# A change to a kernel

A Trainium2 kernel in Tile for eight cores. Each change is traced through the code before it is run; then its result is given, and at the end why.

## The inputs

From the reference program:

~~~python
kernel_name = 'mk_flamingo_gated_d1_seqx_r8_923132'
~~~

The reference program's inputs, by name, type and shape, before any split over the cores:

~~~text
x: bfloat16 [32, 64, 512]
ctx_4096: bfloat16 [32, 64, 512]
mask_1x1xSxS2_ff0: bfloat16 [1, 1, 64, 64]
g_xattn: bfloat16 [1]
g_ffn: bfloat16 [1]
L0_xattn_Wq: bfloat16 [4096, 512]
L0_xattn_Wk: bfloat16 [1024, 512]
L0_xattn_Wv: bfloat16 [1024, 512]
L0_xattn_Wo: bfloat16 [512, 4096]
L0_xattn_q_norm_w: bfloat16 [128]
L0_xattn_k_norm_w: bfloat16 [128]
L0_ffn_gate_w: bfloat16 [16, 512]
L0_ffn_w_gate_up: bfloat16 [16, 256, 512]
L0_ffn_w_down: bfloat16 [16, 512, 128]
L0_ffn_shared_w_gate_up: bfloat16 [1024, 512]
L0_ffn_shared_w_down: bfloat16 [512, 512]
~~~

## The kernel

This version passes the check below.

~~~python
from concourse import mybir
from concourse.masks import make_identity
import concourse.bass as bass
BF = mybir.dt.bfloat16
F32 = mybir.dt.float32
FH = mybir.dt.float16
ALU = mybir.AluOpType
ACT = mybir.ActivationFunctionType
AX = mybir.AxisListType
PSUM = bass.MemoryType.PSUM
def input_shard_spec():
    C = ("core_a", "core_b", "hbm")
    return {
        "x": (C, None, None),
        "ctx_4096": (C, None, None),
        "L0_xattn_Wq": (C, None),
        "L0_xattn_Wo": (None, C),
        "L0_ffn_w_gate_up": (C, None, None),
        "L0_ffn_w_down": (C, None, None),
        "L0_ffn_shared_w_gate_up": (C, None),
        "L0_ffn_shared_w_down": (C, None),
    }
def kernel(tc, ins, outs):
    nc = tc.nc
    out = outs[0]
    x, ctx = ins["x"], ins["ctx_4096"]
    Wq, Wk, Wv, Wo = (ins["L0_xattn_" + n] for n in ("Wq", "Wk", "Wv", "Wo"))
    GU, DN = ins["L0_ffn_w_gate_up"], ins["L0_ffn_w_down"]
    SGU, SD, GW = ins["L0_ffn_shared_w_gate_up"], ins["L0_ffn_shared_w_down"], ins["L0_ffn_gate_w"]
    mask = ins["mask_1x1xSxS2_ff0"]
    groups = [list(range(8))]
    NG = 8
    with (
        tc.sbuf_pool(name="per", bufs=1) as per,
        tc.sbuf_pool(name="wk", bufs=2) as wk,
        tc.tile_pool(name="psA", bufs=2, space=PSUM) as psA,
        tc.tile_pool(name="psB", bufs=1, space=PSUM) as psB,
    ):
        early_cm = tc.sbuf_pool(name="early", bufs=1)
        early = early_cm.__enter__()
        ctx_n = early.tile([128, 2, 512], BF, name="ctx_n")
        x_n = per.tile([128, 2, 512], BF, name="x_n")
        wq_n = early.tile([128, 4, 512], BF, name="wq_n")
        wk_n = early.tile([128, 8, 512], BF, name="wk_n")
        wv_n = early.tile([128, 8, 512], BF, name="wv_n")
        wo_n = early.tile([128, 4, 512], BF, name="wo_n")
        gu_n = early.tile([128, 4, 512], BF, name="gu_n")
        dn_n = early.tile([128, 2, 4, 128], BF, name="dn_n")
        sgu_n = early.tile([128, 512], BF, name="sgu_n")
        sd_n = early.tile([64, 512], BF, name="sd_n")
        gw_n = early.tile([16, 512], BF, name="gw_n")
        maskt = per.tile([128, 64], BF, name="maskt")
        nw = per.tile([128, 2], BF, name="nw")
        gts = per.tile([128, 2], BF, name="gts")
        ctx_r = ctx[:, :, :].rearrange("(t b) s d -> (b s) t d", b=2)
        x_r = x[:, :, :].rearrange("(t b) s d -> (b s) t d", b=2)
        wk_r = Wk[:, :].rearrange("(a p) f -> p a f", p=128)
        wv_r = Wv[:, :].rearrange("(a p) f -> p a f", p=128)
        nc.sync.dma_start(out=ctx_n[:], in_=ctx_r)
        nc.scalar.dma_start(out=wk_n[:, 0:4, :], in_=wk_r[:, 0:4, :])
        nc.sync.dma_start(out=wq_n[:], in_=Wq[:, :].rearrange("(a p) f -> p a f", p=128))
        nc.scalar.dma_start(out=wk_n[:, 4:8, :], in_=wk_r[:, 4:8, :])
        nc.sync.dma_start(out=x_n[:], in_=x_r)
        nc.sync.dma_start(out=wv_n[:, 0:4, :], in_=wv_r[:, 0:4, :])
        nc.sync.dma_start(out=wv_n[:, 4:8, :], in_=wv_r[:, 4:8, :])
        mask2 = mask[:, :, :, :].rearrange("a b q k -> (a b q) k")
        nc.sync.dma_start(out=maskt[0:64, :], in_=mask2)
        nc.sync.dma_start(out=maskt[64:128, :], in_=mask2)
        nc.sync.dma_start(out=wo_n[:], in_=Wo[:, :].rearrange("(a p) f -> p a f", p=128))
        nc.sync.dma_start(out=gu_n[:], in_=GU[:, :, :].rearrange("e (a p) f -> p (e a) f", p=128))
        nc.sync.dma_start(out=dn_n[:], in_=DN[:, :, :].rearrange("e (a p) f -> p e a f", p=128))
        nc.sync.dma_start(out=sgu_n[:], in_=SGU[:, :])
        nc.sync.dma_start(out=sd_n[:], in_=SD[:, :])
        nc.sync.dma_start(out=gw_n[:], in_=GW[:, :])
        with nc.allow_non_contiguous_dma(reason="tiny"):
            nc.sync.dma_start(out=nw[:, 0:1], in_=ins["L0_xattn_q_norm_w"][:].unsqueeze(1))
            nc.sync.dma_start(out=nw[:, 1:2], in_=ins["L0_xattn_k_norm_w"][:].unsqueeze(1))
            nc.sync.dma_start(out=gts[:, 0:1], in_=ins["g_xattn"][:].unsqueeze(0).broadcast_to([128, 1]))
            nc.sync.dma_start(out=gts[:, 1:2], in_=ins["g_ffn"][:].unsqueeze(0).broadcast_to([128, 1]))
        ident = per.tile([128, 128], BF, name="ident")
        make_identity(nc, ident[:])
        identh = per.tile([128, 128], FH, name="identh")
        nc.vector.tensor_copy(out=identh[:], in_=ident[:])
        ones1 = per.tile([128, 1], BF, name="ones1")
        nc.vector.memset(ones1[:], 1.0)
        mhalf = per.tile([128, 8], F32, name="mhalf")
        nc.vector.memset(mhalf[:], -0.5)
        sel = per.tile([16, 16, 128], FH, name="sel")
        nc.vector.tensor_copy(out=sel[:], in_=ident[0:16, 0:16].unsqueeze(2).broadcast_to([16, 16, 128]))
        iota = per.tile([128, 16], F32, name="iota")
        nc.gpsimd.iota(iota[:], [[1, 16]], base=0, channel_multiplier=0, allow_small_or_imprecise_dtypes=True)
        ptz = []
        for i in range(2):
            z = per.tile([128, 2, 4, 128], FH, name=f"ptz{i}")
            nc.gpsimd.memset(z[:], 0.0)
            ptz.append(z)
        flip = [0]
        rot = [0]
        def big(shape, dt, name):
            rot[0] = (rot[0] + 1) % 5
            if rot[0] < 2:
                return psA.tile(shape, dt, name=name, tag="big")
            return psB.tile(shape, dt, name=name, tag=("op", "sp", "pt")[rot[0] - 2])
        def evac(out_ap, in_ap, eng=None):
            if eng is None:
                flip[0] ^= 1
                eng = "v" if flip[0] else "s"
            if eng == "v":
                nc.vector.tensor_copy(out=out_ap, in_=in_ap)
            else:
                nc.scalar.copy(out=out_ap, in_=in_ap)
        def trans(dst, src, nblk, n=128, p=128, tag="tr"):
            pass
        def transpose_rows(nat, T, na, rows=128, eng=None, dt=BF):
            idn = ident if dt == BF else identh
            step = max(1, min(na, 2))
            for a0 in range(0, na, step):
                ps = big([128, step, 4, rows], dt, "ps_tr")
                for a in range(step):
                    for kb in range(4):
                        nc.tensor.transpose(ps[:, a, kb, :], nat(a0 + a)[:, kb * 128:(kb + 1) * 128], idn[0:rows, 0:rows])
                evac(T[:, :, a0 * rows:(a0 + step) * rows].rearrange("p k (a f) -> p a k f", f=rows), ps[:], eng)
        wq_t = early.tile([128, 4, 512], BF, name="wq_t")
        wo_t = early.tile([128, 4, 512], BF, name="wo_t")
        gu_t = per.tile([128, 4, 512], BF, name="gu_t")
        m_t = per.tile([128, 1792], BF, name="m_t")
        wq_all = per.tile([128, 8, 4, 512], BF, name="wq_all")
        wo_all = per.tile([128, 8, 4, 512], BF, name="wo_all")
        wkT = early.tile([128, 4, 1024], BF, name="wkT")
        wvT = early.tile([128, 4, 1024], BF, name="wvT")
        ctxT = early.tile([128, 4, 256], BF, name="ctxT")
        xT = per.tile([128, 4, 256], FH, name="xT")
        gT = per.tile([128, 4, 16], BF, name="gT")
        transpose_rows(lambda a: ctx_n[:, a, :], ctxT, 2)
        transpose_rows(lambda a: wk_n[:, a, :], wkT[:, :, 0:512], 4)
        transpose_rows(lambda a: wq_n[:, a, :], wq_t, 4)
        def gather(cc, dst, src, sem):
            return cc.remote_dma_broadcast_einops(dst, src, remote_sem=sem, repeat="R p f -> S p R f")
        def prep_wo():
            for h0 in range(0, 4, 2):
                ps = big([128, 2, 4, 128], BF, "ps_wo")
                for h in range(2):
                    for a in range(4):
                        nc.tensor.transpose(ps[:, h, a, :], wo_n[:, a, (h0 + h) * 128:(h0 + h + 1) * 128], ident[:])
                evac(wo_t[:, h0:h0 + 2, :], ps[:].rearrange("p h a f -> p h (a f)"))
        with tc.collective(replica_groups=groups, shared_outs=[wq_all[:], wo_all[:]], sems=2) as cc:
            inc0 = gather(cc, wq_all[:].rearrange("p r k f -> p r (k f)"), wq_t[:].rearrange("p k f -> p (k f)"), cc.sems[0])
            prep_wo()
            inc1 = gather(cc, wo_all[:].rearrange("p r k f -> p r (k f)"), wo_t[:].rearrange("p k f -> p (k f)"), cc.sems[1])
            cc.wait_inc(cc.sems[0], inc0, acquire=[wq_all[:]])
            cc.wait_inc(cc.sems[1], inc1, acquire=[wo_all[:]])
        def prep_ffn():
            transpose_rows(lambda a: gu_n[:, a, :], gu_t, 4)
            transpose_rows(lambda a: sgu_n[:], m_t[:, 0:512].rearrange("p (k f) -> p k f", k=4), 1)
            ps = big([128, 4, 64], BF, "ps_sd")
            for kb in range(4):
                nc.tensor.transpose(ps[:, kb, :], sd_n[:, kb * 128:(kb + 1) * 128], ident[0:64, 0:64])
            evac(m_t[:, 512:768].rearrange("p (k f) -> p k f", k=4), ps[:])
            ps = big([128, 8, 128], BF, "ps_dn")
            for e in range(2):
                for a in range(4):
                    nc.tensor.transpose(ps[:, e * 4 + a, :], dn_n[:, e, a, :], ident[:])
            evac(m_t[:, 768:1792].rearrange("p (a f) -> p a f", a=8), ps[:])
        ps = big([128, 4, 16], BF, "ps_g")
        for kb in range(4):
            nc.tensor.transpose(ps[:, kb, :], gw_n[:, kb * 128:(kb + 1) * 128], ident[0:16, 0:16])
        evac(gT[:], ps[:])
        def layernorm(src, dst, lo=None):
            st = wk.tile([128, 6], F32, name="st")
            mv = wk.tile([128, 2], F32, name="mv")
            rs = wk.tile([128, 1], F32, name="rs")
            nc.vector.bn_stats(out=st[:], in_=src)
            nc.vector.bn_aggr(out=mv[:], in_=st[:])
            nc.vector.tensor_scalar(out=rs[:], in0=mv[:, 1:2], scalar1=1e-5, scalar2=None, op0=ALU.add)
            nc.gpsimd.tensor_tensor(out=rs[:], in0=rs[:], in1=mhalf[:, 0:1], op=ALU.pow)
            nc.vector.tensor_scalar(out=dst, in0=src, scalar1=mv[:, 0:1], scalar2=rs[:], op0=ALU.subtract, op1=ALU.mult)
            if lo is not None:
                f = wk.tile([128, 512], F32, name="lnf")
                nc.vector.tensor_scalar(out=f[:], in0=src, scalar1=mv[:, 0:1], scalar2=rs[:], op0=ALU.subtract, op1=ALU.mult)
                nc.gpsimd.tensor_tensor(out=lo, in0=f[:], in1=dst, op=ALU.subtract)
        xh = per.tile([128, 2, 512], FH, name="xh")
        for t in range(2):
            layernorm(x_n[:, t, :], xh[:, t, :])
        transpose_rows(lambda a: xh[:, a, :], xT, 2, dt=FH)
        wqk = per.tile([128, 1], F32, name="wqk")
        nc.vector.tensor_tensor(out=wqk[:], in0=nw[:, 0:1], in1=nw[:, 1:2], op=ALU.mult)
        kT = per.tile([128, 8, 256], FH, name="kT")
        v_sb = per.tile([128, 2, 1024], FH, name="v_sb")
        kh = early.tile([128, 2, 1024], FH, name="kh")
        ksq = early.tile([128, 2, 1024], F32, name="ksq")
        kss = early.tile([128, 2, 8], F32, name="kss")
        krs = early.tile([128, 2, 8], F32, name="krs")
        for half in range(2):
            if half == 1:
                transpose_rows(lambda a: wk_n[:, 4 + a, :], wkT[:, :, 512:1024], 4)
            for t in range(2):
                hs = slice(half * 512, half * 512 + 512)
                kp = big([128, 512], F32, "kp")
                for kb in range(4):
                    nc.tensor.matmul(kp[:], ctxT[:, kb, t * 128:(t + 1) * 128], wkT[:, kb, hs], start=kb == 0, stop=kb == 3)
                nc.scalar.activation(out=ksq[:, t, hs], in_=kp[:], func=ACT.Square)
                gs = slice(half * 4, half * 4 + 4)
                nc.vector.tensor_reduce(out=kss[:, t, gs], in_=ksq[:, t, hs].rearrange("p (g f) -> p g f", f=128), axis=AX.X, op=ALU.add)
                nc.vector.tensor_scalar(out=krs[:, t, gs], in0=kss[:, t, gs], scalar1=1.0 / 128, scalar2=1e-5, op0=ALU.mult, op1=ALU.add)
                nc.gpsimd.tensor_tensor(out=krs[:, t, gs], in0=krs[:, t, gs], in1=mhalf[:, 0:4], op=ALU.pow)
                nc.vector.tensor_tensor(
                    out=kh[:, t, hs].rearrange("p (g f) -> p g f", f=128),
                    in0=kp[:].rearrange("p (g f) -> p g f", f=128),
                    in1=krs[:, t, gs].unsqueeze(2).broadcast_to([128, 4, 128]), op=ALU.mult)
                ps = big([128, 4, 128], FH, "ps_k")
                for g in range(4):
                    nc.tensor.transpose(ps[:, g, :], kh[:, t, (half * 4 + g) * 128:(half * 4 + g + 1) * 128], identh[:])
                nc.vector.tensor_scalar(out=kT[:, gs, t * 128:(t + 1) * 128], in0=ps[:], scalar1=wqk[:], scalar2=None, op0=ALU.mult)
        transpose_rows(lambda a: wv_n[:, a, :], wvT, 8)
        for half in range(2):
            for t in range(2):
                hs = slice(half * 512, half * 512 + 512)
                vp = big([128, 512], F32, "vp")
                for kb in range(4):
                    nc.tensor.matmul(vp[:], ctxT[:, kb, t * 128:(t + 1) * 128], wvT[:, kb, hs], start=kb == 0, stop=kb == 3)
                evac(v_sb[:, t, hs], vp[:])
        prep_ffn()
        early_cm.__exit__(None, None, None)
        late_cm = tc.tile_pool(name="late", bufs=1, reuse_waits="tile")
        late = late_cm.__enter__()
        gu_all = late.tile([128, 8, 4, 512], BF, name="gu_all")
        m_all = late.tile([128, 8, 1792], BF, name="m_all")
        with tc.collective(replica_groups=groups, shared_outs=[gu_all[:], m_all[:]], sems=2, stream="ffn") as cc:
            inc2 = gather(cc, gu_all[:].rearrange("p r k f -> p r (k f)"), gu_t[:].rearrange("p k f -> p (k f)"), cc.sems[0])
            inc3 = gather(cc, m_all[:], m_t[:], cc.sems[1])
            cc.wait_inc(cc.sems[0], inc2, acquire=[gu_all[:]])
            cc.wait_inc(cc.sems[1], inc3, acquire=[m_all[:]])
        oT = per.tile([128, 32, 256], FH, name="oT")
        at = [psB.tile([128, 512], F32, name=f"at{t}", tag=f"acc{t}") for t in range(2)]
        for g in range(NG):
            q_sb = wk.tile([128, 4, 4, 64], FH, name="q_sb")
            q2 = wk.tile([128, 4, 4, 64], BF, name="q2")
            for hp in range(2):
                qp = psA.tile([128, 2, 256], F32, name="qp", tag="big")
                for j in range(2):
                    h = hp * 2 + j
                    for kb in range(4):
                        nc.tensor.matmul(qp[:, j, :], wq_all[:, g, kb, h * 128:(h + 1) * 128], xT[:, kb, :], start=kb == 0, stop=kb == 3)
                qv = qp[:].rearrange("p j (b s) -> p j b s", s=64)
                (nc.scalar.copy if hp else nc.vector.tensor_copy)(out=q_sb[:, :, hp * 2:hp * 2 + 2, :].rearrange("p b j s -> p j b s"), in_=qv)
                nc.scalar.activation(out=q2[:, :, hp * 2:hp * 2 + 2, :].rearrange("p b j s -> p j b s"), in_=qv, func=ACT.Square)
            ssq = psB.tile([128, 8], F32, name="ssq", tag="ssq")
            sp = psB.tile([128, 8, 64], F32, name="sp", tag="sp")
            for hp in range(2):
                for b in range(4):
                    i = hp * 4 + b
                    nc.tensor.matmul(ssq[:, i:i + 1], q2[:, b, hp * 2:hp * 2 + 2, :].rearrange("p j s -> p (j s)"), ones1[:], start=True, stop=True)
            for hp in range(2):
                for b in range(4):
                    i = hp * 4 + b
                    nc.tensor.matmul(sp[:, i, :], q_sb[:, b, hp * 2:hp * 2 + 2, :].rearrange("p j s -> p (j s)"), kT[:, g, b * 64:(b + 1) * 64], start=True, stop=True)
            rq = wk.tile([128, 8], F32, name="rq")
            nc.vector.tensor_scalar(out=rq[:], in0=ssq[:], scalar1=128e-5, scalar2=None, op0=ALU.add)
            nc.gpsimd.tensor_tensor(out=rq[:], in0=rq[:], in1=mhalf[:], op=ALU.pow)
            t1 = wk.tile([128, 8, 64], F32, name="t1")
            nc.vector.tensor_tensor(out=t1[:], in0=sp[:], in1=rq[:].unsqueeze(2).broadcast_to([128, 8, 64]), op=ALU.mult)
            nc.gpsimd.tensor_tensor(out=t1[:], in0=t1[:], in1=maskt[:].unsqueeze(1).broadcast_to([128, 8, 64]), op=ALU.add)
            nm = wk.tile([128, 8], F32, name="nm")
            nc.vector.tensor_reduce(out=nm[:], in_=t1[:], axis=AX.X, op=ALU.max)
            ex = wk.tile([128, 8, 64], FH, name="ex")
            nc.gpsimd.tensor_tensor(out=t1[:], in0=t1[:], in1=nm[:].unsqueeze(2).broadcast_to([128, 8, 64]), op=ALU.subtract)
            nc.scalar.activation(out=ex[:], in_=t1[:], func=ACT.Exp)
            sm = wk.tile([128, 8], F32, name="sm")
            nc.vector.tensor_reduce(out=sm[:], in_=ex[:], axis=AX.X, op=ALU.add)
            nc.vector.reciprocal(out=sm[:], in_=sm[:])
            pr = wk.tile([128, 2, 4, 64], FH, name="pr")
            nc.vector.tensor_tensor(out=pr[:].rearrange("p h b k -> p (h b) k"), in0=ex[:], in1=sm[:].unsqueeze(2).broadcast_to([128, 8, 64]), op=ALU.mult)
            pt = psB.tile([128, 2, 2, 128], FH, name="pt", tag="pt")
            for t in range(2):
                for hp in range(2):
                    nc.tensor.transpose(pt[:, t, hp, :], pr[:, hp, 2 * t:2 * t + 2, :].rearrange("p b k -> p (b k)"), identh[:])
            z = ptz[g % 2]
            for half in range(2):
                pp = slice(half * 64, half * 64 + 64)
                (nc.vector.tensor_copy if half else nc.scalar.copy)(
                    out=z[pp, :, :, pp],
                    in_=pt[pp].rearrange("p t hp (j s) -> p t (hp j) s", s=64))
            for t in range(2):
                op_ = psB.tile([128, 4, 128], F32, name="op_", tag="op")
                nc.tensor.matmul(op_[:].rearrange("p h s -> p (h s)"), v_sb[:, t, g * 128:(g + 1) * 128], z[:, t, :, :].rearrange("p h s -> p (h s)"), start=True, stop=True)
                nc.scalar.copy(out=oT[:, g * 4:g * 4 + 4, t * 128:(t + 1) * 128], in_=op_[:])
            for t in range(2):
                for h in range(4):
                    hd = g * 4 + h
                    nc.tensor.matmul(at[t][:], oT[:, hd, t * 128:(t + 1) * 128], wo_all[:, g, h, :], start=hd == 0, stop=hd == 31)
        tg = per.tile([128, 2], F32, name="tg")
        nc.scalar.activation(out=tg[:], in_=gts[:], func=ACT.Tanh)
        x1 = late.tile([128, 2, 512], F32, name="x1")
        x2h = late.tile([128, 2, 512], FH, name="x2h")
        x2T = late.tile([128, 4, 256], FH, name="x2T")
        x2l = late.tile([128, 2, 512], FH, name="x2l")
        x2lT = late.tile([128, 4, 256], FH, name="x2lT")
        cT = late.tile([16, 256], FH, name="cT")
        for t in range(2):
            nc.vector.scalar_tensor_tensor(out=x1[:, t, :], in0=at[t][:], scalar=tg[:, 0:1], in1=x_n[:, t, :], op0=ALU.mult, op1=ALU.add)
            layernorm(x1[:, t, :], x2h[:, t, :], x2l[:, t, :])
            ps = big([128, 4, 128], FH, "ps_x2")
            for kb in range(4):
                nc.tensor.transpose(ps[:, kb, :], x2h[:, t, kb * 128:(kb + 1) * 128], identh[:])
            evac(x2T[:, :, t * 128:(t + 1) * 128], ps[:])
        for t in range(2):
            ps = big([128, 4, 128], FH, "ps_x2")
            for kb in range(4):
                nc.tensor.transpose(ps[:, kb, :], x2l[:, t, kb * 128:(kb + 1) * 128], identh[:])
            evac(x2lT[:, :, t * 128:(t + 1) * 128], ps[:])
            lp = psB.tile([128, 16], F32, name="lp", tag="ssq")
            for part in range(2):
                for kb in range(4):
                    nc.tensor.matmul(lp[:], (x2T, x2lT)[part][:, kb, t * 128:(t + 1) * 128], gT[:, kb, :], start=part + kb == 0, stop=part + kb == 4)
            lg = wk.tile([128, 16], F32, name="lg")
            nc.vector.tensor_copy(out=lg[:], in_=lp[:])
            mx = wk.tile([128, 8], F32, name="mx")
            ix = wk.tile([128, 8], mybir.dt.uint32, name="ix")
            ixf = wk.tile([128, 2], F32, name="ixf")
            nc.vector.max(out=mx[:], in_=lg[:])
            nc.vector.max_index(out=ix[:], in_max=mx[:], in_values=lg[:])
            nc.vector.tensor_copy(out=ixf[:], in_=ix[:, 0:2])
            dd = wk.tile([128, 1], F32, name="dd")
            nc.vector.tensor_tensor(out=dd[:], in0=mx[:, 0:1], in1=mx[:, 1:2], op=ALU.subtract)
            nc.scalar.activation(out=dd[:], in_=dd[:], func=ACT.Tanh, scale=0.5)
            w12 = wk.tile([128, 2], F32, name="w12")
            nc.vector.tensor_scalar(out=w12[:, 0:1], in0=dd[:], scalar1=0.5, scalar2=0.5, op0=ALU.mult, op1=ALU.add)
            nc.vector.tensor_scalar(out=w12[:, 1:2], in0=dd[:], scalar1=-0.5, scalar2=0.5, op0=ALU.mult, op1=ALU.add)
            c1 = wk.tile([128, 16], F32, name="c1")
            c2 = wk.tile([128, 16], F32, name="c2")
            cb = wk.tile([128, 16], FH, name="cb")
            nc.vector.tensor_scalar(out=c1[:], in0=iota[:], scalar1=ixf[:, 0:1], scalar2=w12[:, 0:1], op0=ALU.is_equal, op1=ALU.mult)
            nc.vector.tensor_scalar(out=c2[:], in0=iota[:], scalar1=ixf[:, 1:2], scalar2=w12[:, 1:2], op0=ALU.is_equal, op1=ALU.mult)
            nc.vector.tensor_tensor(out=cb[:], in0=c1[:], in1=c2[:], op=ALU.add)
            cp = psB.tile([16, 128], FH, name="cp", tag="ssq")
            nc.tensor.transpose(cp[:], cb[:], identh[:])
            nc.vector.tensor_copy(out=cT[:, t * 128:(t + 1) * 128], in_=cp[:])
        yp = [psB.tile([128, 512], F32, name=f"yp{t}", tag=f"acc{t}") for t in range(2)]
        wq_flat = wq_all[:].rearrange("p r k f -> p (r k f)")
        acts = wq_flat[:, 8192:8192 + 5120].rearrange("p (i t) -> p i t", t=256)
        for i in range(20):
            gp = big([128, 2, 256], F32, "gp")
            for j in range(2):
                for kb in range(4):
                    if i < 4:
                        w = m_all[:, j * 4 + i, kb * 128:(kb + 1) * 128]
                    else:
                        r, el = (i - 4) // 2, (i - 4) % 2
                        o = el * 256 + j * 128
                        w = gu_all[:, r, kb, o:o + 128]
                    nc.tensor.matmul(gp[:, j, :], w, x2T[:, kb, :], start=kb == 0, stop=kb == 3)
            sg = wk.tile([128, 256], BF, name="sg")
            nc.scalar.activation(out=sg[:], in_=gp[:, 0, :], func=ACT.Silu)
            if i < 4:
                nc.vector.tensor_tensor(out=acts[:, i, :], in0=gp[:, 1, :], in1=sg[:], op=ALU.mult)
            else:
                e = i - 4
                if e % 2 == 0:
                    cbp = big([128, 2, 256], F32, "cbp")
                    for ee in range(2):
                        nc.tensor.matmul(cbp[:, ee, :], sel[:, e + ee, :], cT[:], start=True, stop=True)
                tm = wk.tile([128, 256], BF, name="tm")
                nc.vector.tensor_tensor(out=tm[:], in0=gp[:, 1, :], in1=sg[:], op=ALU.mult)
                nc.vector.tensor_tensor(out=acts[:, i, :], in0=cbp[:, e % 2, :], in1=tm[:], op=ALU.mult)
        y_bf = wq_flat[:, 13312:14336].rearrange("p (t f) -> p t f", t=2)
        y_all = [wq_flat[:, t * 4096:(t + 1) * 4096].rearrange("p (r f) -> p r f", r=8) for t in range(2)]
        out_r = out[:, :, :].rearrange("(r t b) s d -> t (b s) r d", t=2, b=2)
        with tc.collective(replica_groups=groups, shared_outs=[y_all[0], y_all[1]], sems=2, stream="out") as cc:
            for t in range(2):
                for i in range(20):
                    if i < 4:
                        w = m_all[:, :, 512 + i * 64:512 + (i + 1) * 64]
                        o = yp[t][:].rearrange("p (r f) -> p r f", r=8)
                    else:
                        r, el = (i - 4) // 2, (i - 4) % 2
                        w = m_all[:, r, 768 + el * 512:768 + (el + 1) * 512]
                        o = yp[t][:]
                    nc.tensor.matmul(o, acts[:, i, t * 128:(t + 1) * 128], w, start=i == 0, stop=i == 19)
                nc.vector.scalar_tensor_tensor(out=y_bf[:, t, :], in0=yp[t][:], scalar=tg[:, 1:2], in1=x1[:, t, :], op0=ALU.mult, op1=ALU.add)
                inc = cc.remote_dma_broadcast_einops(y_all[t], y_bf[:, t, :], remote_sem=cc.sems[t], repeat="R p f -> S p R f")
                cc.wait_inc(cc.sems[t], inc, acquire=[y_all[t]])
                nc.sync.dma_start(out=out_r[t], in_=y_all[t])
        late_cm.__exit__(None, None, None)
~~~

## The check

Each version is built for the chip and then run in the instruction-level simulator with its race detector on. The run must end, and the outputs must be finite and agree with the reference within bounds. A version can fail by a data race, a semaphore race, a deadlock, NaN or inf, wrong values, a read of memory that it has not written, or a refusal by the build. The simulator fills memory that was never written with NaN and refuses most reads of bytes that still belong to an earlier tile. Tile gives a tile its slot at its first write; tiles of one tag take their slots in the order in which the code first writes them, while other ready work may be reordered; a deadlock over slots is found when the kernel is built.

## Change 1, to the kernel above

~~~diff
--- before.py
+++ after.py
@@ -14,6 +14,7 @@
         "x": (C, None, None),
         "ctx_4096": (C, None, None),
         "L0_xattn_Wq": (C, None),
+        "L0_xattn_Wv": (C, None),
         "L0_xattn_Wo": (None, C),
         "L0_ffn_w_gate_up": (C, None, None),
         "L0_ffn_w_down": (C, None, None),
@@ -42,7 +43,7 @@
         x_n = per.tile([128, 2, 512], BF, name="x_n")
         wq_n = early.tile([128, 4, 512], BF, name="wq_n")
         wk_n = early.tile([128, 8, 512], BF, name="wk_n")
-        wv_n = early.tile([128, 8, 512], BF, name="wv_n")
+        wv_n = early.tile([128, 512], BF, name="wv_n")
         wo_n = early.tile([128, 4, 512], BF, name="wo_n")
         gu_n = early.tile([128, 4, 512], BF, name="gu_n")
         dn_n = early.tile([128, 2, 4, 128], BF, name="dn_n")
@@ -55,28 +56,12 @@
         ctx_r = ctx[:, :, :].rearrange("(t b) s d -> (b s) t d", b=2)
         x_r = x[:, :, :].rearrange("(t b) s d -> (b s) t d", b=2)
         wk_r = Wk[:, :].rearrange("(a p) f -> p a f", p=128)
-        wv_r = Wv[:, :].rearrange("(a p) f -> p a f", p=128)
-        nc.sync.dma_start(out=ctx_n[:], in_=ctx_r)
-        nc.scalar.dma_start(out=wk_n[:, 0:4, :], in_=wk_r[:, 0:4, :])
         nc.sync.dma_start(out=wq_n[:], in_=Wq[:, :].rearrange("(a p) f -> p a f", p=128))
-        nc.scalar.dma_start(out=wk_n[:, 4:8, :], in_=wk_r[:, 4:8, :])
-        nc.sync.dma_start(out=x_n[:], in_=x_r)
-        nc.sync.dma_start(out=wv_n[:, 0:4, :], in_=wv_r[:, 0:4, :])
-        nc.sync.dma_start(out=wv_n[:, 4:8, :], in_=wv_r[:, 4:8, :])
-        mask2 = mask[:, :, :, :].rearrange("a b q k -> (a b q) k")
-        nc.sync.dma_start(out=maskt[0:64, :], in_=mask2)
-        nc.sync.dma_start(out=maskt[64:128, :], in_=mask2)
-        nc.sync.dma_start(out=wo_n[:], in_=Wo[:, :].rearrange("(a p) f -> p a f", p=128))
-        nc.sync.dma_start(out=gu_n[:], in_=GU[:, :, :].rearrange("e (a p) f -> p (e a) f", p=128))
-        nc.sync.dma_start(out=dn_n[:], in_=DN[:, :, :].rearrange("e (a p) f -> p e a f", p=128))
-        nc.sync.dma_start(out=sgu_n[:], in_=SGU[:, :])
-        nc.sync.dma_start(out=sd_n[:], in_=SD[:, :])
-        nc.sync.dma_start(out=gw_n[:], in_=GW[:, :])
-        with nc.allow_non_contiguous_dma(reason="tiny"):
-            nc.sync.dma_start(out=nw[:, 0:1], in_=ins["L0_xattn_q_norm_w"][:].unsqueeze(1))
-            nc.sync.dma_start(out=nw[:, 1:2], in_=ins["L0_xattn_k_norm_w"][:].unsqueeze(1))
-            nc.sync.dma_start(out=gts[:, 0:1], in_=ins["g_xattn"][:].unsqueeze(0).broadcast_to([128, 1]))
-            nc.sync.dma_start(out=gts[:, 1:2], in_=ins["g_ffn"][:].unsqueeze(0).broadcast_to([128, 1]))
+        nc.scalar.dma_start(out=ctx_n[:], in_=ctx_r)
+        nc.sync.dma_start(out=wk_n[:, 0:4, :], in_=wk_r[:, 0:4, :])
+        nc.scalar.dma_start(out=x_n[:], in_=x_r)
+        nc.sync.dma_start(out=wk_n[:, 4:8, :], in_=wk_r[:, 4:8, :])
+        nc.sync.dma_start(out=wv_n[:], in_=Wv[:, :])
         ident = per.tile([128, 128], BF, name="ident")
         make_identity(nc, ident[:])
         identh = per.tile([128, 128], FH, name="identh")
@@ -100,7 +85,8 @@
             rot[0] = (rot[0] + 1) % 5
             if rot[0] < 2:
                 return psA.tile(shape, dt, name=name, tag="big")
-            return psB.tile(shape, dt, name=name, tag=("op", "sp", "pt")[rot[0] - 2])
+            tag = ("op", "sp", "pt")[rot[0] - 2]
+            return psB.tile(shape, dt, name=name, tag=tag, bufs=2 if tag == "op" else 1)
         def evac(out_ap, in_ap, eng=None):
             if eng is None:
                 flip[0] ^= 1
@@ -120,35 +106,76 @@
                     for kb in range(4):
                         nc.tensor.transpose(ps[:, a, kb, :], nat(a0 + a)[:, kb * 128:(kb + 1) * 128], idn[0:rows, 0:rows])
                 evac(T[:, :, a0 * rows:(a0 + step) * rows].rearrange("p k (a f) -> p a k f", f=rows), ps[:], eng)
-        wq_t = early.tile([128, 4, 512], BF, name="wq_t")
-        wo_t = early.tile([128, 4, 512], BF, name="wo_t")
+        wq_t = [early.tile([128, 4, 256], BF, name=f"wq_t{h}") for h in range(2)]
+        wo_t = [early.tile([128, 2, 512], BF, name=f"wo_t{h}") for h in range(2)]
+        wv_t = early.tile([128, 4, 128], BF, name="wv_t")
         gu_t = per.tile([128, 4, 512], BF, name="gu_t")
         m_t = per.tile([128, 1792], BF, name="m_t")
-        wq_all = per.tile([128, 8, 4, 512], BF, name="wq_all")
-        wo_all = per.tile([128, 8, 4, 512], BF, name="wo_all")
+        wq_all = [per.tile([128, 8, 4, 256], BF, name=f"wq_all{h}") for h in range(2)]
+        wo_all = [per.tile([128, 8, 2, 512], BF, name=f"wo_all{h}") for h in range(2)]
         wkT = early.tile([128, 4, 1024], BF, name="wkT")
-        wvT = early.tile([128, 4, 1024], BF, name="wvT")
+        wvT = early.tile([128, 8, 4, 128], BF, name="wvT")
         ctxT = early.tile([128, 4, 256], BF, name="ctxT")
         xT = per.tile([128, 4, 256], FH, name="xT")
         gT = per.tile([128, 4, 16], BF, name="gT")
+        def gather(cc, dst, src, sem):
+            return cc.remote_dma_broadcast_einops(dst, src, remote_sem=sem, repeat="R p f -> S p R f")
+        def prep_wq(h):
+            ps = big([128, 2, 4, 128], BF, "ps_wq")
+            for a in range(2):
+                for kb in range(4):
+                    nc.tensor.transpose(ps[:, a, kb, :], wq_n[:, 2 * h + a, kb * 128:(kb + 1) * 128], ident[:])
+            nc.vector.tensor_copy(out=wq_t[h][:, :, 0:128], in_=ps[:, 0])
+            return nc.scalar.copy(out=wq_t[h][:, :, 128:256], in_=ps[:, 1])
+        def prep_wo(h):
+            ps = big([128, 2, 4, 128], BF, "ps_wo")
+            for j in range(2):
+                for a in range(4):
+                    nc.tensor.transpose(ps[:, j, a, :], wo_n[:, a, (2 * h + j) * 128:(2 * h + j + 1) * 128], ident[:])
+            nc.vector.tensor_copy(out=wo_t[h][:, 0, :], in_=ps[:, 0].rearrange("p a f -> p (a f)"))
+            return nc.scalar.copy(out=wo_t[h][:, 1, :], in_=ps[:, 1].rearrange("p a f -> p (a f)"))
+        def after(load, dep):
+            tc.add_manual_dep(load.ins, dep.ins.name, mybir.DependencyInfo(mybir.DependencyClass.Sync, mybir.DependencyReason.DATA), reason="dma queue order")
+        cc_cm = tc.collective(replica_groups=groups, shared_outs=[wq_all[0][:], wq_all[1][:], wo_all[0][:], wo_all[1][:], wvT[:]], sems=5)
+        cc = cc_cm.__enter__()
+        incs = []
+        def send(i, dst, src):
+            inc = gather(cc, dst, src, cc.sems[i])
+            cc.wait_inc(cc.sems[i], inc, acquire=[dst])
+        prep_wq(0)
+        send(0, wq_all[0][:].rearrange("p r k f -> p r (k f)"), wq_t[0][:].rearrange("p k f -> p (k f)"))
+        gate0 = prep_wq(1)
+        d = nc.sync.dma_start(out=wo_n[:], in_=Wo[:, :].rearrange("(a p) f -> p a f", p=128))
+        after(d, gate0)
+        mask2 = mask[:, :, :, :].rearrange("a b q k -> (a b q) k")
+        for h in range(2):
+            d = nc.sync.dma_start(out=maskt[h * 64:h * 64 + 64, :], in_=mask2)
+            after(d, gate0)
+        with nc.allow_non_contiguous_dma(reason="tiny"):
+            for d in (
+                nc.sync.dma_start(out=nw[:, 0:1], in_=ins["L0_xattn_q_norm_w"][:].unsqueeze(1)),
+                nc.sync.dma_start(out=nw[:, 1:2], in_=ins["L0_xattn_k_norm_w"][:].unsqueeze(1)),
+                nc.sync.dma_start(out=gts[:, 0:1], in_=ins["g_xattn"][:].unsqueeze(0).broadcast_to([128, 1])),
+                nc.sync.dma_start(out=gts[:, 1:2], in_=ins["g_ffn"][:].unsqueeze(0).broadcast_to([128, 1])),
+            ):
+                after(d, gate0)
         transpose_rows(lambda a: ctx_n[:, a, :], ctxT, 2)
         transpose_rows(lambda a: wk_n[:, a, :], wkT[:, :, 0:512], 4)
-        transpose_rows(lambda a: wq_n[:, a, :], wq_t, 4)
-        def gather(cc, dst, src, sem):
-            return cc.remote_dma_broadcast_einops(dst, src, remote_sem=sem, repeat="R p f -> S p R f")
-        def prep_wo():
-            for h0 in range(0, 4, 2):
-                ps = big([128, 2, 4, 128], BF, "ps_wo")
-                for h in range(2):
-                    for a in range(4):
-                        nc.tensor.transpose(ps[:, h, a, :], wo_n[:, a, (h0 + h) * 128:(h0 + h + 1) * 128], ident[:])
-                evac(wo_t[:, h0:h0 + 2, :], ps[:].rearrange("p h a f -> p h (a f)"))
-        with tc.collective(replica_groups=groups, shared_outs=[wq_all[:], wo_all[:]], sems=2) as cc:
-            inc0 = gather(cc, wq_all[:].rearrange("p r k f -> p r (k f)"), wq_t[:].rearrange("p k f -> p (k f)"), cc.sems[0])
-            prep_wo()
-            inc1 = gather(cc, wo_all[:].rearrange("p r k f -> p r (k f)"), wo_t[:].rearrange("p k f -> p (k f)"), cc.sems[1])
-            cc.wait_inc(cc.sems[0], inc0, acquire=[wq_all[:]])
-            cc.wait_inc(cc.sems[1], inc1, acquire=[wo_all[:]])
+        ps = big([128, 4, 128], BF, "ps_wv")
+        for kb in range(4):
+            nc.tensor.transpose(ps[:, kb, :], wv_n[:, kb * 128:(kb + 1) * 128], ident[:])
+        gate1 = nc.scalar.copy(out=wv_t[:], in_=ps[:])
+        send(1, wvT[:].rearrange("p r k f -> p r (k f)"), wv_t[:].rearrange("p k f -> p (k f)"))
+        send(2, wq_all[1][:].rearrange("p r k f -> p r (k f)"), wq_t[1][:].rearrange("p k f -> p (k f)"))
+        def late_loads(gate):
+            for d in (
+                nc.sync.dma_start(out=gu_n[:], in_=GU[:, :, :].rearrange("e (a p) f -> p (e a) f", p=128)),
+                nc.sync.dma_start(out=dn_n[:], in_=DN[:, :, :].rearrange("e (a p) f -> p e a f", p=128)),
+                nc.sync.dma_start(out=sgu_n[:], in_=SGU[:, :]),
+                nc.sync.dma_start(out=sd_n[:], in_=SD[:, :]),
+                nc.sync.dma_start(out=gw_n[:], in_=GW[:, :]),
+            ):
+                after(d, gate)
         def prep_ffn():
             transpose_rows(lambda a: gu_n[:, a, :], gu_t, 4)
             transpose_rows(lambda a: sgu_n[:], m_t[:, 0:512].rearrange("p (k f) -> p k f", k=4), 1)
@@ -161,10 +188,10 @@
                 for a in range(4):
                     nc.tensor.transpose(ps[:, e * 4 + a, :], dn_n[:, e, a, :], ident[:])
             evac(m_t[:, 768:1792].rearrange("p (a f) -> p a f", a=8), ps[:])
-        ps = big([128, 4, 16], BF, "ps_g")
-        for kb in range(4):
-            nc.tensor.transpose(ps[:, kb, :], gw_n[:, kb * 128:(kb + 1) * 128], ident[0:16, 0:16])
-        evac(gT[:], ps[:])
+            ps = big([128, 4, 16], BF, "ps_g")
+            for kb in range(4):
+                nc.tensor.transpose(ps[:, kb, :], gw_n[:, kb * 128:(kb + 1) * 128], ident[0:16, 0:16])
+            evac(gT[:], ps[:])
         def layernorm(src, dst, lo=None):
             st = wk.tile([128, 6], F32, name="st")
             mv = wk.tile([128, 2], F32, name="mv")
@@ -210,84 +237,161 @@
                 ps = big([128, 4, 128], FH, "ps_k")
                 for g in range(4):
                     nc.tensor.transpose(ps[:, g, :], kh[:, t, (half * 4 + g) * 128:(half * 4 + g + 1) * 128], identh[:])
-                nc.vector.tensor_scalar(out=kT[:, gs, t * 128:(t + 1) * 128], in0=ps[:], scalar1=wqk[:], scalar2=None, op0=ALU.mult)
-        transpose_rows(lambda a: wv_n[:, a, :], wvT, 8)
-        for half in range(2):
+                last_k = nc.vector.tensor_scalar(out=kT[:, gs, t * 128:(t + 1) * 128], in0=ps[:], scalar1=wqk[:], scalar2=None, op0=ALU.mult)
+                if half == 0 and t == 0:
+                    late_loads(last_k)
+        def v_proj(half):
             for t in range(2):
                 hs = slice(half * 512, half * 512 + 512)
-                vp = big([128, 512], F32, "vp")
-                for kb in range(4):
-                    nc.tensor.matmul(vp[:], ctxT[:, kb, t * 128:(t + 1) * 128], wvT[:, kb, hs], start=kb == 0, stop=kb == 3)
-                evac(v_sb[:, t, hs], vp[:])
-        prep_ffn()
-        early_cm.__exit__(None, None, None)
-        late_cm = tc.tile_pool(name="late", bufs=1, reuse_waits="tile")
-        late = late_cm.__enter__()
-        gu_all = late.tile([128, 8, 4, 512], BF, name="gu_all")
-        m_all = late.tile([128, 8, 1792], BF, name="m_all")
-        with tc.collective(replica_groups=groups, shared_outs=[gu_all[:], m_all[:]], sems=2, stream="ffn") as cc:
-            inc2 = gather(cc, gu_all[:].rearrange("p r k f -> p r (k f)"), gu_t[:].rearrange("p k f -> p (k f)"), cc.sems[0])
-            inc3 = gather(cc, m_all[:], m_t[:], cc.sems[1])
-            cc.wait_inc(cc.sems[0], inc2, acquire=[gu_all[:]])
-            cc.wait_inc(cc.sems[1], inc3, acquire=[m_all[:]])
+                vp = psB.tile([128, 512], F32, name="vp", tag="op", bufs=2)
+                for kb in range(4):
+                    nc.tensor.matmul(vp[:].rearrange("p (r f) -> p r f", r=4), ctxT[:, kb, t * 128:(t + 1) * 128], wvT[:, half * 4:half * 4 + 4, kb, :], start=kb == 0, stop=kb == 3)
+                evac(v_sb[:, t, hs], vp[:], "vs"[t])
         oT = per.tile([128, 32, 256], FH, name="oT")
-        at = [psB.tile([128, 512], F32, name=f"at{t}", tag=f"acc{t}") for t in range(2)]
-        for g in range(NG):
-            q_sb = wk.tile([128, 4, 4, 64], FH, name="q_sb")
-            q2 = wk.tile([128, 4, 4, 64], BF, name="q2")
-            for hp in range(2):
-                qp = psA.tile([128, 2, 256], F32, name="qp", tag="big")
-                for j in range(2):
-                    h = hp * 2 + j
-                    for kb in range(4):
-                        nc.tensor.matmul(qp[:, j, :], wq_all[:, g, kb, h * 128:(h + 1) * 128], xT[:, kb, :], start=kb == 0, stop=kb == 3)
-                qv = qp[:].rearrange("p j (b s) -> p j b s", s=64)
-                (nc.scalar.copy if hp else nc.vector.tensor_copy)(out=q_sb[:, :, hp * 2:hp * 2 + 2, :].rearrange("p b j s -> p j b s"), in_=qv)
-                nc.scalar.activation(out=q2[:, :, hp * 2:hp * 2 + 2, :].rearrange("p b j s -> p j b s"), in_=qv, func=ACT.Square)
-            ssq = psB.tile([128, 8], F32, name="ssq", tag="ssq")
-            sp = psB.tile([128, 8, 64], F32, name="sp", tag="sp")
+        acc = [psB.tile([128, 512], F32, name=f"at{t}", tag=f"acc{t}") for t in range(2)]
+        st_ = [dict() for _ in range(NG)]
+        def hi(i):
+            return i // 4, 2 * (i % 4)
+        def q_mm(i, hp):
+            half, s0 = hi(i)
+            qp = psA.tile([128, 2, 256], F32, name="qp", tag="big")
+            for j in range(2):
+                for kb in range(4):
+                    nc.tensor.matmul(qp[:, j, :], wq_all[half][:, s0 + hp, kb, j * 128:(j + 1) * 128], xT[:, kb, :], start=kb == 0, stop=kb == 3)
+            st_[i]["qp", hp] = qp
+        def q_ev(i, hp):
+            d = st_[i]
+            if hp == 0:
+                d["q"] = wk.tile([128, 4, 4, 64], FH, name="q_sb")
+                d["q2"] = wk.tile([128, 4, 4, 64], BF, name="q2")
+            qv = d["qp", hp][:].rearrange("p j (b s) -> p j b s", s=64)
+            nc.vector.tensor_copy(out=d["q"][:, :, hp * 2:hp * 2 + 2, :].rearrange("p b j s -> p j b s"), in_=qv)
+            nc.scalar.activation(out=d["q2"][:, :, hp * 2:hp * 2 + 2, :].rearrange("p b j s -> p j b s"), in_=qv, func=ACT.Square)
+        def s_mm(i):
+            d = st_[i]
+            _, s0 = hi(i)
+            d["ssq"] = ssq = psB.tile([128, 8], F32, name="ssq", tag="pt")
+            d["sp"] = sp = psB.tile([128, 8, 64], F32, name="sp", tag="sp")
             for hp in range(2):
                 for b in range(4):
-                    i = hp * 4 + b
-                    nc.tensor.matmul(ssq[:, i:i + 1], q2[:, b, hp * 2:hp * 2 + 2, :].rearrange("p j s -> p (j s)"), ones1[:], start=True, stop=True)
+                    n = hp * 4 + b
+                    nc.tensor.matmul(ssq[:, n:n + 1], d["q2"][:, b, hp * 2:hp * 2 + 2, :].rearrange("p j s -> p (j s)"), ones1[:], start=True, stop=True)
             for hp in range(2):
                 for b in range(4):
-                    i = hp * 4 + b
-                    nc.tensor.matmul(sp[:, i, :], q_sb[:, b, hp * 2:hp * 2 + 2, :].rearrange("p j s -> p (j s)"), kT[:, g, b * 64:(b + 1) * 64], start=True, stop=True)
-            rq = wk.tile([128, 8], F32, name="rq")
-            nc.vector.tensor_scalar(out=rq[:], in0=ssq[:], scalar1=128e-5, scalar2=None, op0=ALU.add)
+                    n = hp * 4 + b
+                    nc.tensor.matmul(sp[:, n, :], d["q"][:, b, hp * 2:hp * 2 + 2, :].rearrange("p j s -> p (j s)"), kT[:, s0 + hp, b * 64:(b + 1) * 64], start=True, stop=True)
+        def c_rq(i):
+            d = st_[i]
+            d["rq"] = rq = wk.tile([128, 8], F32, name="rq")
+            nc.vector.tensor_scalar(out=rq[:], in0=d["ssq"][:], scalar1=128e-5, scalar2=None, op0=ALU.add)
             nc.gpsimd.tensor_tensor(out=rq[:], in0=rq[:], in1=mhalf[:], op=ALU.pow)
-            t1 = wk.tile([128, 8, 64], F32, name="t1")
-            nc.vector.tensor_tensor(out=t1[:], in0=sp[:], in1=rq[:].unsqueeze(2).broadcast_to([128, 8, 64]), op=ALU.mult)
+        def c_t1(i):
+            d = st_[i]
+            d["t1"] = t1 = wk.tile([128, 8, 64], F32, name="t1")
+            nc.vector.tensor_tensor(out=t1[:], in0=d["sp"][:], in1=d["rq"][:].unsqueeze(2).broadcast_to([128, 8, 64]), op=ALU.mult)
             nc.gpsimd.tensor_tensor(out=t1[:], in0=t1[:], in1=maskt[:].unsqueeze(1).broadcast_to([128, 8, 64]), op=ALU.add)
+        def c_max(i):
+            d = st_[i]
+            t1 = d["t1"]
             nm = wk.tile([128, 8], F32, name="nm")
             nc.vector.tensor_reduce(out=nm[:], in_=t1[:], axis=AX.X, op=ALU.max)
-            ex = wk.tile([128, 8, 64], FH, name="ex")
             nc.gpsimd.tensor_tensor(out=t1[:], in0=t1[:], in1=nm[:].unsqueeze(2).broadcast_to([128, 8, 64]), op=ALU.subtract)
-            nc.scalar.activation(out=ex[:], in_=t1[:], func=ACT.Exp)
+        def c_exp(i):
+            d = st_[i]
+            d["ex"] = ex = wk.tile([128, 8, 64], FH, name="ex")
+            nc.scalar.activation(out=ex[:], in_=d["t1"][:], func=ACT.Exp)
+        def c_pr(i):
+            d = st_[i]
+            ex = d["ex"]
             sm = wk.tile([128, 8], F32, name="sm")
             nc.vector.tensor_reduce(out=sm[:], in_=ex[:], axis=AX.X, op=ALU.add)
             nc.vector.reciprocal(out=sm[:], in_=sm[:])
-            pr = wk.tile([128, 2, 4, 64], FH, name="pr")
+            d["pr"] = pr = wk.tile([128, 2, 4, 64], FH, name="pr")
             nc.vector.tensor_tensor(out=pr[:].rearrange("p h b k -> p (h b) k"), in0=ex[:], in1=sm[:].unsqueeze(2).broadcast_to([128, 8, 64]), op=ALU.mult)
+        def pt_mm(i):
+            d = st_[i]
             pt = psB.tile([128, 2, 2, 128], FH, name="pt", tag="pt")
             for t in range(2):
                 for hp in range(2):
-                    nc.tensor.transpose(pt[:, t, hp, :], pr[:, hp, 2 * t:2 * t + 2, :].rearrange("p b k -> p (b k)"), identh[:])
-            z = ptz[g % 2]
+                    nc.tensor.transpose(pt[:, t, hp, :], d["pr"][:, hp, 2 * t:2 * t + 2, :].rearrange("p b k -> p (b k)"), identh[:])
+            z = ptz[i % 2]
             for half in range(2):
                 pp = slice(half * 64, half * 64 + 64)
                 (nc.vector.tensor_copy if half else nc.scalar.copy)(
                     out=z[pp, :, :, pp],
                     in_=pt[pp].rearrange("p t hp (j s) -> p t (hp j) s", s=64))
-            for t in range(2):
-                op_ = psB.tile([128, 4, 128], F32, name="op_", tag="op")
-                nc.tensor.matmul(op_[:].rearrange("p h s -> p (h s)"), v_sb[:, t, g * 128:(g + 1) * 128], z[:, t, :, :].rearrange("p h s -> p (h s)"), start=True, stop=True)
-                nc.scalar.copy(out=oT[:, g * 4:g * 4 + 4, t * 128:(t + 1) * 128], in_=op_[:])
-            for t in range(2):
-                for h in range(4):
-                    hd = g * 4 + h
-                    nc.tensor.matmul(at[t][:], oT[:, hd, t * 128:(t + 1) * 128], wo_all[:, g, h, :], start=hd == 0, stop=hd == 31)
+        def pv_mm(i):
+            _, s0 = hi(i)
+            z = ptz[i % 2]
+            for t in range(2):
+                op_ = psB.tile([128, 4, 128], F32, name="op_", tag="op", bufs=2)
+                for hp in range(2):
+                    nc.tensor.matmul(op_[:, 2 * hp:2 * hp + 2, :], v_sb[:, t, (s0 + hp) * 128:(s0 + hp + 1) * 128], z[:, t, 2 * hp:2 * hp + 2, :], start=True, stop=True)
+                st_[i]["op", t] = op_
+        def o_ev(i):
+            for t in range(2):
+                nc.scalar.copy(out=oT[:, i * 4:i * 4 + 4, t * 128:(t + 1) * 128], in_=st_[i]["op", t][:])
+        def o_mm(t, i):
+            half, s0 = hi(i)
+            for j in range(4):
+                hd = i * 4 + j
+                nc.tensor.matmul(acc[t][:], oT[:, hd, t * 128:(t + 1) * 128], wo_all[half][:, s0 + j // 2, j % 2, :], start=hd == 0, stop=hd == 31)
+        late_ = {}
+        def open_ffn():
+            cc_cm.__exit__(None, None, None)
+            early_cm.__exit__(None, None, None)
+            late_["cm"] = tc.tile_pool(name="late", bufs=1, reuse_waits="tile")
+            late_["p"] = late_["cm"].__enter__()
+            late_["gu"] = gu_all = late_["p"].tile([128, 8, 4, 512], BF, name="gu_all")
+            late_["m"] = m_all = late_["p"].tile([128, 8, 1792], BF, name="m_all")
+            with tc.collective(replica_groups=groups, shared_outs=[gu_all[:], m_all[:]], sems=2, stream="ffn") as c2:
+                inc2 = gather(c2, gu_all[:].rearrange("p r k f -> p r (k f)"), gu_t[:].rearrange("p k f -> p (k f)"), c2.sems[0])
+                inc3 = gather(c2, m_all[:], m_t[:], c2.sems[1])
+                c2.wait_inc(c2.sems[0], inc2, acquire=[gu_all[:]])
+                c2.wait_inc(c2.sems[1], inc3, acquire=[m_all[:]])
+        ET = mybir.EngineType
+        fill = {5: [(0, 0), (0, 1)], 6: [(0, 2), (0, 3)], 7: [(0, 4), (0, 5)], 8: [(1, 1), (1, 2), (1, 3), (0, 6)], 9: [(1, 5), (0, 7), (1, 6), (1, 7)]}
+        pre = {8: [(1, 0)], 9: [(1, 4)]}
+        with tc.manual_schedule(engines={ET.PE, ET.Activation, ET.DVE, ET.Pool}):
+            for i in range(NG + 2):
+                if 1 <= i <= NG:
+                    c_t1(i - 1)
+                if i < NG:
+                    q_mm(i, 0)
+                    q_ev(i, 0)
+                if i >= 2:
+                    pt_mm(i - 2)
+                if 1 <= i <= NG:
+                    c_max(i - 1)
+                if i < NG:
+                    q_mm(i, 1)
+                    q_ev(i, 1)
+                for c in pre.get(i, ()):
+                    o_mm(*c)
+                if i >= 2:
+                    pv_mm(i - 2)
+                    o_ev(i - 2)
+                if i < NG:
+                    s_mm(i)
+                    c_rq(i)
+                if 1 <= i <= NG:
+                    c_exp(i - 1)
+                    c_pr(i - 1)
+                if i < 2:
+                    v_proj(i)
+                if i == 0:
+                    prep_wo(0)
+                    send(3, wo_all[0][:].rearrange("p r h f -> p r (h f)"), wo_t[0][:].rearrange("p h f -> p (h f)"))
+                    prep_wo(1)
+                    send(4, wo_all[1][:].rearrange("p r h f -> p r (h f)"), wo_t[1][:].rearrange("p h f -> p (h f)"))
+                if i == 2:
+                    prep_ffn()
+                if i == 3:
+                    open_ffn()
+                for c in fill.get(i, ()):
+                    o_mm(*c)
+        late, late_cm, gu_all, m_all = late_["p"], late_["cm"], late_["gu"], late_["m"]
+        at = acc
         tg = per.tile([128, 2], F32, name="tg")
         nc.scalar.activation(out=tg[:], in_=gts[:], func=ACT.Tanh)
         x1 = late.tile([128, 2, 512], F32, name="x1")
@@ -308,7 +412,7 @@
             for kb in range(4):
                 nc.tensor.transpose(ps[:, kb, :], x2l[:, t, kb * 128:(kb + 1) * 128], identh[:])
             evac(x2lT[:, :, t * 128:(t + 1) * 128], ps[:])
-            lp = psB.tile([128, 16], F32, name="lp", tag="ssq")
+            lp = psB.tile([128, 16], F32, name="lp", tag="pt")
             for part in range(2):
                 for kb in range(4):
                     nc.tensor.matmul(lp[:], (x2T, x2lT)[part][:, kb, t * 128:(t + 1) * 128], gT[:, kb, :], start=part + kb == 0, stop=part + kb == 4)
@@ -332,12 +436,12 @@
             nc.vector.tensor_scalar(out=c1[:], in0=iota[:], scalar1=ixf[:, 0:1], scalar2=w12[:, 0:1], op0=ALU.is_equal, op1=ALU.mult)
             nc.vector.tensor_scalar(out=c2[:], in0=iota[:], scalar1=ixf[:, 1:2], scalar2=w12[:, 1:2], op0=ALU.is_equal, op1=ALU.mult)
             nc.vector.tensor_tensor(out=cb[:], in0=c1[:], in1=c2[:], op=ALU.add)
-            cp = psB.tile([16, 128], FH, name="cp", tag="ssq")
+            cp = psB.tile([16, 128], FH, name="cp", tag="pt")
             nc.tensor.transpose(cp[:], cb[:], identh[:])
             nc.vector.tensor_copy(out=cT[:, t * 128:(t + 1) * 128], in_=cp[:])
         yp = [psB.tile([128, 512], F32, name=f"yp{t}", tag=f"acc{t}") for t in range(2)]
-        wq_flat = wq_all[:].rearrange("p r k f -> p (r k f)")
-        acts = wq_flat[:, 8192:8192 + 5120].rearrange("p (i t) -> p i t", t=256)
+        wq_flat = [w[:].rearrange("p r k f -> p (r k f)") for w in wq_all]
+        acts = wq_flat[1][:, 0:5120].rearrange("p (i t) -> p i t", t=256)
         for i in range(20):
             gp = big([128, 2, 256], F32, "gp")
             for j in range(2):
@@ -362,8 +466,8 @@
                 tm = wk.tile([128, 256], BF, name="tm")
                 nc.vector.tensor_tensor(out=tm[:], in0=gp[:, 1, :], in1=sg[:], op=ALU.mult)
                 nc.vector.tensor_tensor(out=acts[:, i, :], in0=cbp[:, e % 2, :], in1=tm[:], op=ALU.mult)
-        y_bf = wq_flat[:, 13312:14336].rearrange("p (t f) -> p t f", t=2)
-        y_all = [wq_flat[:, t * 4096:(t + 1) * 4096].rearrange("p (r f) -> p r f", r=8) for t in range(2)]
+        y_bf = wq_flat[1][:, 5120:6144].rearrange("p (t f) -> p t f", t=2)
+        y_all = [wq_flat[0][:, t * 4096:(t + 1) * 4096].rearrange("p (r f) -> p r f", r=8) for t in range(2)]
         out_r = out[:, :, :].rearrange("(r t b) s d -> t (b s) r d", t=2, b=2)
         with tc.collective(replica_groups=groups, shared_outs=[y_all[0], y_all[1]], sems=2, stream="out") as cc:
             for t in range(2):
~~~

### Trace

1. The hunks, in order.
 - Input spec: `L0_xattn_Wv` is sharded on dim 0; `wv_n` becomes [128, 512].
 - Loads: x, ctx and Wk change queues. The other loads move later and are tied with `after`.
 - `big`: tag "op" gets two slots; "sp" and "pt" keep one each.
 - Weights: `wq_t`, `wo_t`, `wq_all` and `wo_all` become pairs of halves, and `wvT` becomes [128, 8, 4, 128] and is gathered. One collective has five semaphores.
 - `ps_g` moves into `prep_ffn`. `late_loads` hangs on the first `last_k`.
 - Attention: a software pipeline of ten trips inside `tc.manual_schedule` over PE, Activation, DVE and Pool. `prep_wo`, `prep_ffn` and `open_ffn` run inside it.
 - Tag "ssq" is gone; `ssq`, `lp` and `cp` use "pt".
 - Tail: `acts` and `y_bf` sit in `wq_all[1]`, `y_all` in `wq_all[0]`.

2. PSUM banks. psA "big" has 2; psB has "op" 2, "sp" 1, "pt" 1, "acc0" 1, "acc1" 1. The sum is 8, which is what the Trainium skill's PSUM page gives per partition. The largest tiles, such as [128, 2, 4, 128] BF, are 2048 bytes, one bank. The space closes.

3. SBUF. `per`, `wk` and `late` keep their byte counts, since each pair of halves equals the old tile (2 x 16 KiB for 32 KiB). In `early`, `wv_n` falls from 8 KiB to 1 KiB, `wv_t` adds 1 KiB and `wvT` stays at 8 KiB. The total does not grow.

4. Sharded Wv. `wv_n[:]` takes this core's 128 rows. Four transposes give `wv_t[p, kb, f]`, with p a model-dim index in block kb and f a row of the shard. The gather puts rank r at `wvT[:, r]`. `v_proj` reads `wvT[:, half*4:half*4+4, kb, :]`, which is [128, 4, 128], into `vp` viewed as r = 4. Column half*512 + r*128 + f is the old one. This closes.

5. Head order. For trip n, half = n // 4 and s0 = 2*(n % 4). At n = 5: half 1, s0 2, ranks 2 and 3, their heads 2 and 3. `wq_all[1][:, 2 + hp, kb, j*128:...]`, `kT[:, s0 + hp]`, `v_sb` at (s0 + hp)*128 and `wo_all[1][:, s0 + j // 2, j % 2, :]` all name the same heads. `prep_wo(h)` fills `wo_t[h]` from wo_n column blocks 2h and 2h+1, matching. The values agree.

6. Output accumulation. For t = 0, `fill` gives n = 0..7 in order; for t = 1, `pre` gives 0 at trip 8, `fill` 1, 2, 3, then `pre` 4 at trip 9 and `fill` 5, 6, 7. Each has 32 matmuls, start at hd 0 and stop at hd 31. At trip 5, `o_ev` has run for 0..3, so (0, 0) and (0, 1) are written. At trip 9, (1, 7) follows `o_ev(7)`. No read comes early.

7. Tag "pt" in the pipeline. Trip n writes pt in `pt_mm(n-2)` and both evacuations come directly after; then `s_mm(n)` writes `ssq` and `c_rq(n)` reads it in the same trip. Each reader is issued before the next tile's first write. This closes. Tag "op" likewise: `pv_mm` is followed by `o_ev`, `v_proj` by `evac`.

8. Tag "sp". `s_mm(n)` writes `sp`, and its only reader is `c_t1(n)`, issued at the head of trip n + 1. Between those points lies everything after `s_mm` in trip n. Does anything there ask for "sp"? At n = 0 there is `prep_wo(0)`, and at n = 2 `prep_ffn()`; both call `big`, which rotates the tags. The count decides.

9. Count of `big` calls before `prep_wo(0)`:
 - `prep_wq(0)` 1, `prep_wq(1)` 2.
 - ctx transposes: na = 2, step = 2, call 3. First half of wk: na = 4, calls 4 and 5.
 - `ps_wv` call 6. `xh` transposes, na = 2, call 7.
 - Key loop, half 0: kp and ps_k twice, calls 8 to 11. Half 1: wk transposes 12 and 13, then 14 to 17.
 - `v_proj` now uses `psB.tile(... tag="op")` directly, so it does not count. `ps_g` is inside `prep_ffn`, not yet called.
 Call 18 is `ps_wo` of `prep_wo(0)`: rot = 18 mod 5 = 3, and `("op", "sp", "pt")[1]` is "sp".

10. Follow call 18. Tag "sp" has one slot, held by `sp` of `s_mm(0)` until `c_t1(0)`, which is `nc.vector.tensor_tensor(out=t1[:], in0=d["sp"][:], ...)`, has read it. The transposes of `prep_wo(0)` on PE must wait for that release. On DVE the order as written is: `c_rq(0)`, the `v_proj(0)` evacuation, `nc.vector.tensor_copy(out=wo_t[h][:, 0, :], in_=ps[:, 0]...)`, and only in trip 1 `c_t1(0)`. The copy needs the transposes; the transposes need the slot; the slot needs `c_t1(0)`; `c_t1(0)` stands behind the copy on DVE.

11. Can DVE take `c_t1(0)` first? The block is `tc.manual_schedule(engines={ET.PE, ET.Activation, ET.DVE, ET.Pool})`, which lists both PE and DVE, so by its name the written order is kept on them. The Trainium skill's PSUM page says VectorE's queue is strict FIFO, so once the order is fixed a stuck copy is not overtaken. If the block did allow reordering, `c_t1(0)` could go ahead and the cycle would open; that is the only escape, and it would empty the block of its purpose.

12. `prep_ffn` at trip 2. `prep_wo(1)` is call 19 ("pt"). `prep_ffn` makes calls 20 to 25: big, big, op, sp, pt, big. Call 23, `ps_sd`, wants "sp" while `sp` of `s_mm(2)` waits for `c_t1(2)` in trip 3. The evacuations of calls 23, 24 and 25 alternate engines, so at least one is on DVE ahead of `c_t1(2)`, and PE reaches 24 and 25 only after 23. The same cycle occurs a second time, independently.

13. Remaining places. `open_ffn` closes the first collective before `early`, and `prep_ffn`'s reads of `early` tiles come before. `acts` covers 0..5119 and `y_bf` 5120..6143 of 8192 elements in `wq_all[1]`; the two `y_all` fill the 8192 of `wq_all[0]`. In the first collective, each `send` pairs its own semaphore and increment with its own wait, over indices 0 to 4. No fault shows there.

14. Weighing. Arithmetic, heads, banks and bytes agree. The cycle on the single "sp" slot at `prep_wo(0)` comes from a fixed count and the written order of PE and DVE, so it does not depend on timing; the one at `prep_ffn` would follow. A slot deadlock is found when the kernel is built, ahead of any numeric check. The forecast is a deadlock; the doubt left is how strictly `manual_schedule` keeps the order.

Verdict before the run: it deadlocks (chance of passing: 7 in 100).

### Result

The version deadlocked.

~~~text
concourse.bass_interp.DeadlockException: Deadlock detected!
Tile ps_wo_424 (needed by I-425, InstMatmult from kernel.py::134) is waiting for a slot of tag 'sp' of pool 'psB' (bufs=1); all of that tag's slots are held by sp_392.
If the tiles on a line above must be live at the same time, raise bufs= for their tag or give some of them another tag.
Core 0, ins I-426, InstMatmult from kernel.py::134 deadlocked waiting for instruction I-425, InstMatmult from kernel.py::134 to start in instruction I-426
Core 0, ins I-427, InstMatmult from kernel.py::134 deadlocked waiting for instruction I-426, InstMatmult from kernel.py::134 to start in instruction I-427
Core 0, ins I-429, InstMatmult from kernel.py::134 deadlocked waiting for instruction I-428, InstMatmult from kernels/tile_own_9
~~~

## Trying a fix

Steps 8 to 10 found it: `ps_wo_424` is call 18 of `big`, in `prep_wo(0)`; `sp_392` is the tile of `s_mm(0)` holding the one slot of 'sp', and I-425 is its first transpose. Step 12's `ps_sd` needs the same cure. The message's last line is cut.

~~~diff
--- before.py
+++ after.py
@@ -82,9 +82,10 @@
         flip = [0]
         rot = [0]
+        mid = ["sp"]
         def big(shape, dt, name):
             rot[0] = (rot[0] + 1) % 5
             if rot[0] < 2:
                 return psA.tile(shape, dt, name=name, tag="big")
-            tag = ("op", "sp", "pt")[rot[0] - 2]
+            tag = ("op", mid[0], "pt")[rot[0] - 2]
             return psB.tile(shape, dt, name=name, tag=tag, bufs=2 if tag == "op" else 1)
         def evac(out_ap, in_ap, eng=None):
@@ -353,4 +354,5 @@
         fill = {5: [(0, 0), (0, 1)], 6: [(0, 2), (0, 3)], 7: [(0, 4), (0, 5)], 8: [(1, 1), (1, 2), (1, 3), (0, 6)], 9: [(1, 5), (0, 7), (1, 6), (1, 7)]}
         pre = {8: [(1, 0)], 9: [(1, 4)]}
+        mid[0] = "op"
         with tc.manual_schedule(engines={ET.PE, ET.Activation, ET.DVE, ET.Pool}):
             for i in range(NG + 2):
@@ -392,4 +394,5 @@
                     o_mm(*c)
         late, late_cm, gu_all, m_all = late_["p"], late_["cm"], late_["gu"], late_["m"]
+        mid[0] = "sp"
         at = acc
         tg = per.tile([128, 2], F32, name="tg")
~~~

Inside the pipeline `big` now gives calls 18 and 23 the tag "op", whose tiles are all evacuated before the next request in the written order; "pt" is free too, since `c_rq` has read `ssq`. The bank total stays 8. After the loop `c_t1(7)` has freed "sp". The doubt left is a fault the first one hid: the collective left open across the block, or the pool closed inside it. Chance of passing: 66 in 100.

The patched version passed the check.

The run confirms that moving calls 18 and 23 off "sp" lets the kernel build and agree with the reference; it was not run on a chip. The patch cures the fault and keeps the pipeline, giving up only the "sp" bank for these two calls. The block's end and restored rotation were tested only together with that. The forecast's "evacuated before the next request" is false: `pv_mm` requests two `op_` tiles before `o_ev`, which two slots allow.

## Why change 1 failed

The deciding rule comes from the notes on slots and the message: a holder's last reader must not stand behind work that needs the next tile of a one-slot tag, on engines that keep the written order. In the kernel that passed, `prep_wo` and `prep_ffn` ran before the attention loop, and `t1` read `sp` within the same trip, so no call of `big` stood between.

On a chip. The build stops while the instructions are being ordered, so no program exists and nothing reaches a chip.

The trace in hindsight. The forecast was right. Steps 9 and 10 decided it, and both hold. Step 11 rested on the name of `tc.manual_schedule` for keeping PE and DVE in written order; the deadlock bears that out and removes the doubt left in step 14. Step 12's second cycle never showed in a run, since the build stopped first. The patched version does not have it, because `ps_sd` then takes a slot of "op". Step 7 is wrong to say "likewise" of tag "op": `pv_mm` writes its second `op_` before `o_ev` reads the first. Step 1 is too wide in saying that the other loads move later and are tied with `after`: the loads of `wq_n` and `wv_n` stay with the first loads and are not tied. The placement of data in steps 4 to 6 was not run in the failing version; the patched version leaves it unchanged and passes.

To carry over. When a helper that rotates PSUM tags is moved into a hand-ordered pipeline, count its calls to learn which tag each gets, and check that the call will find a slot: if live tiles hold all the slots of the tag it gets, the last reader of the tile whose slot it takes must not be written behind work that waits for that call.
